# A change to a kernel

A Trainium2 kernel in raw Bass. Each change is traced through the code before it is run; then its result is given, and at the end why.

## The inputs

From the reference program:

~~~python
kernel_name = 'mk_adaln_d1_jaxref_r8_d61b3a'
_drawn_inputs = setup_inputs
def setup_inputs(seed: int=0):
    np.random.seed(seed)
    _w = jnp.asarray
    def _L0_attn_setup():
        import jax, jax.numpy as jnp
        import numpy as np
        INFTY_APPROX = 1e+30
        ROTARY_BASE = 10000.0
        ATTN_SCALE = 1.0 / 128.0
        def rope(x):
            T, D = (x.shape[-2], x.shape[-1])
            half = D // 2
            pos = jnp.arange(T, dtype=jnp.float32)[:, None]
            freqs = jnp.power(ROTARY_BASE, -jnp.arange(half, dtype=jnp.float32) / half)[None, :]
            rad = pos * freqs
            cos = jnp.cos(rad).astype(x.dtype)
            sin = jnp.sin(rad).astype(x.dtype)
            even, odd = jnp.split(x, 2, axis=-1)
            r_even = even * cos - odd * sin
            r_odd = even * sin + odd * cos
            return jnp.concatenate([r_even, r_odd], axis=-1)
        key = jax.random.key(seed)
        ks = jax.random.split(key, 5)
        B, T, M, H, D = (2, 256, 256, 16, 128)
        stddev = M ** (-0.5)
        return {'x': jax.random.normal(ks[0], (B, T, M), dtype=jnp.float32), 'wq': stddev * jax.random.normal(ks[1], (M, H, D), dtype=jnp.float32), 'wk': stddev * jax.random.normal(ks[2], (M, H, D), dtype=jnp.float32), 'wv': stddev * jax.random.normal(ks[3], (M, H, D), dtype=jnp.float32), 'wo': stddev * jax.random.normal(ks[4], (H, D, M), dtype=jnp.float32)}
    _L0_attn_in = _L0_attn_setup()
    def _L0_ffn_setup():
        import jax, jax.numpy as jnp
        import numpy as np
        B, S, H, E, K, I = (2, 128, 256, 32, 8, 96)
        key = jax.random.key(seed)
        ks = jax.random.split(key, 5)
        scaled = lambda k, shp, fan: jax.random.normal(k, shp, jnp.float32) * fan ** (-0.5)
        return {'hidden_states': jax.random.normal(ks[0], (B, S, H), jnp.float32), 'router_w': scaled(ks[1], (E, H), H), 'w_gate': scaled(ks[2], (E, H, I), H), 'w_up': scaled(ks[3], (E, H, I), H), 'w_down': scaled(ks[4], (E, I, H), I)}
    _L0_ffn_in = _L0_ffn_setup()
    _L0_c = _w((lambda *s: np.random.randn(*s).astype(np.float32) * 0.05)(4, 256))
    _L0_wmod = _w((lambda *s: np.random.randn(*s).astype(np.float32) * 0.05)(256, 6 * 256) * 256 ** (-0.5))
    _d = {'L0_attn_x': _L0_attn_in['x'], 'L0_attn_wq': _L0_attn_in['wq'], 'L0_attn_wk': _L0_attn_in['wk'], 'L0_attn_wv': _L0_attn_in['wv'], 'L0_attn_wo': _L0_attn_in['wo'], 'L0_ffn_router_w': _L0_ffn_in['router_w'], 'L0_ffn_w_gate': _L0_ffn_in['w_gate'], 'L0_ffn_w_up': _L0_ffn_in['w_up'], 'L0_ffn_w_down': _L0_ffn_in['w_down'], 'L0_c': _L0_c, 'L0_wmod': _L0_wmod}
    _x0 = _d['L0_attn_x']
    _d['L0_attn_x'] = jax.random.normal(jax.random.fold_in(jax.random.key(seed), 1), (4, 512, 256), dtype=_x0.dtype)
    del _x0
    return _d
def setup_inputs(seed=0):
    import zlib
    import numpy as np
    out = dict(_drawn_inputs(seed))
    spreads = {}
    factors = {'L0_attn_wq': 7.871, 'L0_attn_wk': 7.798}
    for name, (base, spread) in spreads.items():
        noise = np.random.default_rng([zlib.crc32(name.encode()), seed]).standard_normal(out[name].shape)
        drawn = base * np.exp(spread * noise) if base else spread * noise
        out[name] = jnp.asarray(drawn.astype(out[name].dtype))
    for name, factor in factors.items():
        out[name] = (out[name] * factor).astype(out[name].dtype)
    return out
~~~

## The kernel

This version passes the check below. Parts that the changes do not touch are left out, as marked.

~~~python
import numpy as np
import concourse.bass as bass
from concourse import mybir
from contextlib import ExitStack
F32 = mybir.dt.float32
F32R = mybir.dt.float32r
BF16 = mybir.dt.bfloat16
ALU = mybir.AluOpType
ACT = mybir.ActivationFunctionType
AX = mybir.AxisListType
P = 128
B, T, M = 4, 512, 256
H, D = 16, 128
E, I, TOPK = 32, 96, 8
N = B * T
NT = N // P
TB = T // P
C = M // P
HEADS = B * H
PAIRS = H // 2
PER_PAIR = 2 * B
LOOPS = PAIRS - 1
FIRST = 3
CH = E * I // P
STEPS = CH * B
GROUP = 3
PER_GROUP = GROUP * B
GROUPS = CH // GROUP
FIRST_STEP = PER_GROUP + 3
EPS = 1e-5
KS = 3 * E
QB = [3, 2, 1, 0]
SA, CA, GA, SB_, CB, GB = range(6)
AFTER_GATE = {9: 6, 10: 8, 11: 10}
AFTER_UP = {3: 0, 4: 1, 5: 2, 6: 3, 7: 4, 8: 5, 9: 7, 10: 9, 11: 11}
Y_CREDIT = 4
ADD_CREDIT = 1
def build(nc, x, xT, cT, wmod, rwT, rope, ident, identb, maskf, selb, wqk, wv, wo, wgu, wd, outT):
    ctx = ExitStack()
    with ctx:
        def sb(name, shape, dt=F32):
            return ctx.enter_context(nc.sbuf_tensor(name, shape, dt))
        def sem(name):
            return ctx.enter_context(nc.semaphore(name))
# ... lines 45 to 55 left out
        mod = sb("mod", [P, 6 * C, B])
# ... lines 57 to 68 left out
        def ab(name, shape, dt=F32):
            return att.enter_context(nc.sbuf_tensor(name, shape, dt))
# ... lines 71 to 115 left out
        PS = ctx.enter_context(nc.psum_tensor("PS", [P, 8, T], F32))
# ... lines 117 to 119 left out
        Op = PS[:, 6, :]
# ... lines 121 to 139 left out
        mod_ready = sem("mod_ready")
# ... lines 141 to 166 left out
        v_out = sem("v_out")
# ... lines 168 to 195 left out
        def reach(eng, s, v):
            if not isinstance(v, int) or v > 0:
                eng.wait_ge(s, v)
        def place(s):
            return (s % GROUP, s // GROUP) if s < PER_GROUP else ((s // B) % GROUP, s % B)
        def x1_bank(u):
            return (0, 1, 0, 1, 2, 3, 6, 7)[u]
        def h2_bank(i):
            return (0, 1, 4, 5, 5, 5, 5, 5)[i]
        def cols(b):
            return slice(b * T, (b + 1) * T)
        @block.sync
        def _(sp):
            def load_x(b):
                sp.dma_start(xn[:, b * TB:(b + 1) * TB, :], x[:, b * TB:(b + 1) * TB, :]).then_inc(ld_x[b], 16)
            load_x(0)
            sp.dma_start(c_sb[:, :, :], cT).then_inc(ld_c, 16)
# ... lines 213 to 249 left out
        def _(pe):
            def mm3(out, hi, lo, rhs_hi, rhs_lo, k, n):
                nc.tensor.matmul(out, hi, rhs_hi, start=(k == 0), stop=False)
                nc.tensor.matmul(out, hi, rhs_lo, start=False, stop=False)
                return nc.tensor.matmul(out, lo, rhs_hi, start=False, stop=(k == n - 1))
            def modulation(q0, q1):
                for q in range(q0, q1):
                    for c in range(C):
                        last = nc.tensor.matmul(Op[:, q * B:(q + 1) * B], wmod_sb[:, c, q * P:(q + 1) * P],
                                                c_silu[:, c, :], start=(c == 0), stop=(c == C - 1))
                last.then_inc(mod_done, 1)
            def turn_h(i, bank):
                b, c = divmod(i % (B * C), C)
                pe.wait_ge(normed_x, NT * (i // (B * C)) + (b + 1) * TB)
                for t in range(TB):
                    last = nc.tensor.transpose(PS[:, bank, t * P:(t + 1) * P],
                                               xn[:, b * TB + t, c * P:(c + 1) * P], id_f[:, :])
                last.then_inc(ln_turned, 1)
            def turn_x1(u):
                for i in range(2 * u, 2 * u + 2):
                    for c in range(C):
                        o = (i % 2) * M + c * P
                        last = nc.tensor.transpose(PS[:, x1_bank(u), o:o + P], accT[:, c, i * P:(i + 1) * P], id_f[:, :])
                last.then_inc(x1_turned, 1)
# ... lines 274 to 276 left out
            pe.wait_ge(ld_id, 16)
            for t in range(TB):
                pe.wait_ge(normed_x, t + 1)
                for c in range(C):
                    last = nc.tensor.transpose(PS[:, 4 + c, t * P:(t + 1) * P], xn[:, t, c * P:(c + 1) * P], id_f[:, :])
                    if t == TB - 1:
                        last.then_inc(ln_turned, 1)
            def proj_qk(j, b, k):
                for c in range(C):
                    last = mm3(QKp[:, k], qk_hi[:, j, c, k], qk_lo[:, j, c, k],
                               hT_hi[:, c, cols(b)], hT_lo[:, c, cols(b)], c, C)
                last.then_inc(qk_done, 1)
            def proj_v(b, half):
                for t in range(2):
                    tok = slice(b * T + (2 * half + t) * P, b * T + (2 * half + t + 1) * P)
                    for c in range(C):
                        last = mm3(VYp[:, t * 2 * D:(t + 1) * 2 * D], hT_hi[:, c, tok], hT_lo[:, c, tok],
                                   v_hi[:, c, :], v_lo[:, c, :], c, C)
                last.then_inc(v_done, 1)
            def attend_v(par, j, upar):
                for kt in range(TB):
                    last = nc.tensor.matmul(Op[:, kt * P:T], vals[:, upar, kt, j * D:(j + 1) * D],
                                            probT[:, par, kt, kt * P:T], start=(kt == 0), stop=(kt == TB - 1))
                last.then_inc(pv_done, 1)
            def proj_o(upar, c):
                for j in range(2):
                    last = mm3(VYp, o_hi[:, j, c * P:(c + 1) * P], o_lo[:, j, c * P:(c + 1) * P],
                               ao_hi[:, upar, j, :], ao_lo[:, upar, j, :], j, 2)
                last.then_inc(projected, 1)
            def head(base, s, last_heads=False):
                m = base + s
                par = s % 2
                def score(o):
                    qb = QB[o]
                    w = max(qb + 1, 2) * P
                    if o == 0:
                        pe.wait_ge(rot_lo_done, m * 2 + 2)
                    reach(pe, exped, m * 4 + (o - 1) if not isinstance(m, int) or m * 4 + o - 1 > 0 else 0)
                    q = slice(qb * P, (qb + 1) * P)
                    mm3(Sp[:, o % 2, 0:w], rot_hi[:, par, 0, q], rot_lo[:, par, 0, q],
                        rot_hi[:, par, 1, 0:w], rot_lo[:, par, 1, 0:w], 0, 1).then_inc(scored, 1)
                def turn(o):
                    qb = QB[o]
                    pe.wait_ge(scaled, m * 4 + (o + 1))
                    reach(pe, pt_out, m * 4 + (o - 1) if not isinstance(m, int) or m > 0 else o - 1)
                    for kt in range(qb + 1):
                        last = nc.tensor.transpose(Tp[:, o % 2, kt * P:(kt + 1) * P],
                                                   prob[:, qb, kt * P:(kt + 1) * P], id_f[:, :])
                    last.then_inc(turned, 1)
                def qk(hs, k):
                    if last_heads and hs >= HEADS:
                        return
                    nj, nb = hs % 2, hs % PER_PAIR // 2
                    if k == 0 and nb == 0:
                        pe.wait_ge(wlo_qk, pair * 2 + (hs // PER_PAIR * 2 + nj + 1))
                    if k == 0 and nj == 0 and isinstance(m, int) and hs < PER_PAIR:
                        pe.wait_ge(h_lo, (nb + 1) * C)
                    pe.wait_ge(roped, m * 2 + (2 * (hs - s) + k - 1))
                    proj_qk(nj, nb, k)
                pair = base_pair[0]
                if s in (1, 2) and isinstance(m, int):
                    i = (s + 1) * C
                    pe.wait_ge(v_out, s + 2)
                    turn_h(i, 7)
                if last_heads and s == HEADS - 1:
                    pe.wait_ge(added, HEADS - 4 + ADD_CREDIT)
                    pe.wait_ge(roped, 2 * HEADS)
                    turn_x1(0)
                    turn_x1(1)
                score(0)
                score(1)
                if s in (1, 2) and isinstance(m, int):
                    pe.wait_ge(h_ready, i + 1)
                    turn_h(i + 1, 7)
                qk(s + 1, 1)
                score(2)
                if last_heads and s == HEADS - 1:
                    for u in range(2, 4):
                        pe.wait_ge(x1_measured, u - 1)
                        pe.wait_ge(x1_copied, u - 1)
                        turn_x1(u)
                if not isinstance(m, int) or m >= 1:
                    pe.wait_ge(pt_out, m * 4)
                    pe.wait_ge(v_out, m + 1)
                    reach(pe, ao_lo_done, m - 1 if not isinstance(m, int) or m > 1 else 0)
                    if isinstance(m, int) and m == 1:
                        pe.wait_ge(mod_ready, 2)
                    attend_v(1 - par, (s - 1) % 2, ((s - 1) // 2) % 2)
                turn(0)
                score(3)
                if not last_heads or s < HEADS - 2:
                    v = (s + 2) % PER_PAIR
                    if v == 0:
                        pe.wait_ge(wlo_v, pair + ((s + 2) // PER_PAIR + 1))
                    if not isinstance(m, int) or m >= 3:
                        pe.wait_ge(added, m + (ADD_CREDIT - 2))
                    if isinstance(m, int) and m <= 2:
                        pe.wait_ge(h_lo, 2 * C)
                        pe.wait_ge(h_ready, (m + 2) * C)
                    if isinstance(m, int) and m == 2:
                        pe.wait_ge(h_lo, 3 * C)
                    pe.wait_ge(v_out, m + 2)
                    proj_v(v // 2, v % 2)
                turn(1)
                turn(2)
                qk(s + 2, 0)
                if not isinstance(m, int) or m >= 2:
                    y_stage(m - 2, s - 2, pair, last_heads)
                turn(3)
            def y_stage(y, s, pair, last_heads=False):
                if s % PER_PAIR == 0:
                    pe.wait_ge(wlo_o, s // PER_PAIR + 1 if isinstance(y, int) else pair + (s // PER_PAIR + 1))
                pe.wait_ge(ao_lo_done, y + (2 - s % 2))
                pe.wait_ge(added, y + ADD_CREDIT)
                pe.wait_ge(v_out, min(y + 5, HEADS) if isinstance(y, int) else y + 5)
                proj_o((s // 2) % 2, s % 2)
            base_pair = [0]
# ... lines 394 to 398 left out
            for i in range(C, 2 * C):
                pe.wait_ge(h_ready, i - 1)
                turn_h(i, 4 + i % 2)
            pe.wait_ge(wlo_v, 1)
            proj_v(0, 0)
# ... lines 404 to 407 left out
            modulation(2 * C, 6 * C)
            pe.wait_ge(v_out, 1)
            proj_v(0, 1)
            pe.wait_ge(h_ready, 2 * C)
            for m in range(FIRST):
                head(0, m)
            pe.wait_ge(h_lo, B * C)
            with pe.Fori(0, LOOPS) as p:
                base_pair[0] = p
                for s in range(FIRST, FIRST + PER_PAIR):
                    head(p * PER_PAIR, s)
            base_pair[0] = 0
            for s in range(FIRST + LOOPS * PER_PAIR, HEADS):
                head(0, s, last_heads=True)
            pe.wait_ge(pt_out, 4 * HEADS)
            pe.wait_ge(ao_lo_done, HEADS - 1)
# ... lines 424 to 431 left out
            def logits(half):
                pe.wait_ge(h2_ready, 2 * C * (half + 1))
                pe.wait_ge(ld_router, 16)
                for i in range(NT // 2):
                    tok = slice((half * NT // 2 + i) * P, (half * NT // 2 + i + 1) * P)
                    for c in range(C):
                        last = nc.tensor.matmul(PS[:, 5, i * E:(i + 1) * E], h2_f[:, c, tok], rw_sb[:, c, :],
                                                start=(c == 0), stop=(c == C - 1))
                last.then_inc(logits_done, 1)
            def turn_w(half):
                pe.wait_ge(w_split, half + 1)
                pe.wait_ge(ld_mask, 32)
                wps = PS[:, 5, :].bitcast(BF16)
                for i in range(NT // 2):
                    last = nc.tensor.transpose(wps[0:KS, i * P:(i + 1) * P],
                                               w_b[:, half * NT // 2 + i].rearrange("p s e -> p (s e)"), id_b[:, :])
                last.then_inc(wT_done, 1)
# ... lines 449 to 454 left out
            def gate_up(j, b, k, t):
                bank = (0 if k == 0 else 2) + t % 2
                for c in range(C):
                    last = mm3(PS[:, bank], gu_hi[:, j, c, k], gu_lo[:, j, c, k],
                               hT_hi[:, c, cols(b)], hT_lo[:, c, cols(b)], c, C)
                return last
            def down(j, par):
                for c in range(C):
                    last = mm3(PS[:, 6 + c], d_hi[:, j, c * P:(c + 1) * P], d_lo[:, j, c * P:(c + 1) * P],
                               hv_hi[:, par], hv_lo[:, par], 0, 1)
                last.then_inc(down_done, 1)
# ... lines 466 to 481 left out
            def step(base, s, grp):
                t = base + s
                j, b = place(s)
                if b == 0:
                    pe.wait_ge(wlo_e, grp + (s // B + 1) if isinstance(base, int) else grp * GROUP + (s // B + 1))
                reach(pe, sil_done, t - 1)
                gate_up(j, b, 0, s).then_inc(g_done, 1)
                select(base, s, grp)
                pe.wait_ge(hv_done, t - 1)
                gate_up(j, b, 1, s).then_inc(u_done, 1)
                down_stage(t - 1, s - 1)
            def down_stage(t, s):
                pe.wait_ge(hv_lo_done, t + 1)
                reach(pe, y_added, t)
                down(place(s)[0], s % 2)
            def weigh(u):
                if u == 0:
                    pe.wait_ge(ld_sel, 16)
                select(0, u, 0)
                if u == 1:
                    pe.wait_ge(x1_copied, NT // 2)
                if u > 0:
                    down_stage(u - 1, u - 1)
            def turn_h2_late(i):
                reach(pe, h2_ready, i if i > 2 * C else 0)
                turn_h(B * C + i, h2_bank(i))
# ... lines 508 to 547 left out
        def _(act):
            act.wait_ge(ld_c, 16)
            nc.scalar.activation(c_silu[:, :, :], c_sb[:, :, :], ACT.Silu).then_inc(silu_c, 1)
            def split_qk(j, n, used):
                act.wait_ge(ld_qk, n)
                reach(act, qk_done, used)
                nc.scalar.activation(qk_hi[:, j], raw_qk[:, j], ACT.Copy).then_inc(whi_qk, 1)
            def split_v(n, used):
                act.wait_ge(ld_v, n)
                reach(act, v_done, used)
                nc.scalar.activation(v_hi[:, :, :], raw_v[:, :, :], ACT.Copy).then_inc(whi_v, 1)
            def split_o(n, used):
                act.wait_ge(ld_o, n)
                reach(act, projected, used)
                nc.scalar.activation(o_hi[:, :, :], raw_o[:, :, :], ACT.Copy).then_inc(whi_o, 1)
            def h_high(b):
                for c in range(C):
                    i = b * C + c
                    act.wait_ge(h_ready, i + 1)
                    nc.scalar.activation(hT_hi[:, c, cols(b)], h_f[:, i % 4], ACT.Copy).then_inc(h_hi, 1)
            def deviation(n, t0, t1):
                act.wait_ge(var_ready, n)
                nc.scalar.activation(std[:, t0:t1], std[:, t0:t1], ACT.Sqrt).then_inc(std_ready, 1)
            deviation(1, 0, TB)
            act.wait_ge(ld_qk, 32)
            nc.scalar.activation(qk_hi[:, 0], raw_qk[:, 0], ACT.Copy).then_inc(whi_qk, 1)
            h_high(0)
            nc.scalar.activation(qk_hi[:, 1], raw_qk[:, 1], ACT.Copy).then_inc(whi_qk, 1)
            split_v(16, 0)
            deviation(2, TB, NT)
            def split_e(j, n, used):
                act.wait_ge(ld_e[j], n)
                reach(act, down_done, used)
                nc.scalar.activation(gu_hi[:, j], raw_gu[:, j], ACT.Copy)
                nc.scalar.activation(d_hi[:, j], raw_d[:, j], ACT.Copy).then_inc(whi_e, 1)
            def v_copy(v, s):
                act.wait_ge(v_done, v + 1)
                if not isinstance(v, int) or v >= 4:
                    act.wait_ge(pv_done, v - (2 + s % 2))
                nc.scalar.activation(vals[:, (s // 2) % 2, 2 * (s % 2):2 * (s % 2) + 2, :],
                                     VYp.rearrange("p (t d) -> p t d", t=2), ACT.Copy).then_inc(v_out, 1)
            def head(base, s, pair, last_heads=False):
                m = base + s
                par = s % 2
                def exp(o):
                    qb = QB[o]
                    w = (qb + 1) * P
                    act.wait_ge(maxed, m * 4 + (o + 1))
                    reach(act, turned, m * 4 + (o - 3) if not isinstance(m, int) or m > 0 else 0)
                    nc.scalar.activation(prob[:, qb, 0:w], Sp[:, o % 2, 0:w], ACT.Exp, bias=negmax[:, par, o:o + 1],
                                         scale=-1.0, accum_out=rowsum[:, par, o:o + 1]).then_inc(exped, 1)
                def pt_copy(o):
                    qb = QB[o]
                    act.wait_ge(turned, m * 4 + (o + 1))
                    reach(act, pv_done, m - 1 if not isinstance(m, int) or m > 1 else 0)
                    nc.scalar.activation(probT[:, par, 0:qb + 1, qb * P:(qb + 1) * P],
                                         Tp[:, o % 2, 0:(qb + 1) * P].rearrange("p (k q) -> p k q", q=P),
                                         ACT.Copy).then_inc(pt_out, 1)
                if not last_heads:
                    nl = s // PER_PAIR
                    r = s % PER_PAIR
                    if r == 6:
                        split_v(pair * 16 + 16 * (nl + 2), pair * 8 + 8 * (nl + 1))
                        split_qk(0, pair * 32 + 32 * (nl + 2), pair * 16 + (16 * nl + 14))
                    if r == 7:
                        split_qk(1, pair * 32 + 32 * (nl + 2), pair * 16 + (16 * nl + 16))
                if s % PER_PAIR == 2:
                    nl = s // PER_PAIR
                    split_o(pair * 16 + 16 * (nl + 1), pair * 8 + (8 * nl + Y_CREDIT))
                more = not last_heads or s < HEADS - 1
                if isinstance(m, int) and m in (1, 2):
                    h_high(m + 1)
                exp(0)
                if last_heads and s == HEADS - 1:
                    copy_x1(0)
                    copy_x1(1)
                exp(1)
                if more:
                    rot_high(m + 1, s + 1, 0)
                exp(2)
                if not isinstance(m, int) or m >= 1:
                    out_high(m - 1, s - 1)
                pt_copy(0)
                if last_heads and s == HEADS - 1:
                    copy_x1(2)
                    copy_x1(3)
                if more:
                    rot_high(m + 1, s + 1, 1)
                exp(3)
                if not last_heads or s < HEADS - 2:
                    v_copy(m + 2, s + 2)
                if last_heads and s == HEADS - 1:
                    deviation(3, 0, NT // 2)
                pt_copy(1)
                pt_copy(2)
                pt_copy(3)
                if last_heads and s == HEADS - 2:
                    act.wait_ge(qk_done, 2 * HEADS)
                    act.wait_ge(v_done, HEADS)
                    act.wait_ge(wlo_o, PAIRS)
                    split_e(0, 32, 0)
                    split_e(1, 32, 0)
                if last_heads and s == HEADS - 1:
                    split_e(2, 32, 0)
            def copy_x1(u):
                act.wait_ge(x1_measured, u + 1)
                nc.scalar.activation(xn[:, 2 * u:2 * u + 2, :],
                                     PS[:, x1_bank(u)].rearrange("p (t m) -> p t m", t=2),
                                     ACT.Copy).then_inc(x1_copied, 1)
            def rot_high(h, s, k):
                act.wait_ge(rotated, h * 2 + (k + 1))
                reach(act, scored, h * 4 - 4 if not isinstance(h, int) or h > 1 else 0)
                nc.scalar.activation(rot_hi[:, s % 2, k], rot_f[:, k], ACT.Copy).then_inc(rot_hi_done, 1)
            def out_high(h, s):
                act.wait_ge(pv_done, h + 1)
                act.wait_ge(projected, h + (Y_CREDIT - 2 - s % 2))
                nc.scalar.activation(ao_hi[:, (s // 2) % 2, s % 2, :], Op, ACT.Copy).then_inc(ao_hi_done, 1)
            v_copy(0, 0)
            rot_high(0, 0, 0)
            rot_high(0, 0, 1)
            v_copy(1, 1)
            h_high(1)
            for m in range(FIRST):
                head(0, m, 0)
            with act.Fori(0, LOOPS) as p:
                for s in range(FIRST, FIRST + PER_PAIR):
                    head(p * PER_PAIR, s, p)
            for s in range(FIRST + LOOPS * PER_PAIR, HEADS):
                head(0, s, 0, last_heads=True)
            out_high(HEADS - 1, HEADS - 1)
            def modulate(i):
                b, c = divmod(i, C)
                act.wait_ge(ln_turned, B * C + i + 1)
                nc.scalar.activation(h2_f[:, c, cols(b)], PS[:, h2_bank(i)], ACT.Identity,
                                     bias=mod[:, SB_ * C + c, b:b + 1],
                                     scale=mod[:, CB * C + c, b:b + 1]).then_inc(h2_ready, 1)
            def high2(i):
                b, c = divmod(i, C)
                act.wait_ge(h2_ready, i + 1)
                nc.scalar.activation(hT_hi[:, c, cols(b)], h2_f[:, c, cols(b)], ACT.Copy).then_inc(h_hi, 1)
            def router_exp(half):
                act.wait_ge(shifted, half + 1)
                t = slice(half * NT // 2, (half + 1) * NT // 2)
                nc.scalar.activation(ex[:, t, :], logit[:, t, :], ACT.Exp).then_inc(ex_done, 1)
            def silu(t, s):
                act.wait_ge(g_done, t + 1)
                reach(act, silw_done, t - 1)
                nc.scalar.activation(sil[:, s % 2], PS[:, s % 2], ACT.Silu).then_inc(sil_done, 1)
            def high(t, s):
                act.wait_ge(hv_done, t + 1)
                reach(act, down_done, t - 1)
                nc.scalar.activation(hv_hi[:, s % 2], hv[:, s % 2], ACT.Copy).then_inc(hv_hi_done, 1)
            def step(base, s, grp, end=False):
                t = base + s
                silu(t, s)
                high(t, s)
                q = s // B + 2
                if s >= PER_GROUP and s % B == 1 and not (end and q >= CH):
                    split_e(q % GROUP, grp * 32 + 32 * (q // GROUP + 1), base + (s - 1))
            for i in range(C):
                modulate(i)
            for i in range(C):
                high2(i)
            copy_x1(4)
            copy_x1(5)
            for i in range(C, 2 * C):
                modulate(i)
            for i in range(C, 2 * C):
                high2(i)
# ... lines 717 to 746 left out
        def _(dve):
            chain = [0]
            def settle(ins):
                chain[0] += 1
                ins.then_inc(dve_step, 1)
                dve.wait_ge(dve_step, chain[0])
            def measure(t, src):
                return nc.vector.bn_stats(stats[:, t, :], src)
            def variances(t0, t1):
                for t in range(t0, t1):
                    last = nc.vector.bn_aggr(meanvar[:, t, :], stats[:, t, :])
                settle(last)
                nc.vector.tensor_scalar(std[:, t0:t1], meanvar[:, t0:t1, 1], EPS, None, ALU.add).then_inc(var_ready, 1)
            def inverses(n, t0, t1):
                dve.wait_ge(std_ready, n)
                settle(nc.vector.reciprocal(rstd[:, t0:t1], std[:, t0:t1]))
            def norm(t0, t1):
                for t in range(t0, t1):
                    nc.vector.tensor_scalar(xn[:, t, :], xn[:, t, :], meanvar[:, t, 0:1], rstd[:, t:t + 1],
                                            ALU.subtract, ALU.mult).then_inc(normed_x, 1)
            def modulate(i):
                b, c = divmod(i, C)
                dve.wait_ge(ln_turned, i + 1)
                reach(dve, h_lo, i - 3)
                bank = 4 + i % 2 if i < 2 * C else 7
                nc.vector.tensor_scalar(h_f[:, i % 4], PS[:, bank], mod[:, CA * C + c, b:b + 1],
                                        mod[:, SA * C + c, b:b + 1], ALU.mult, ALU.add).then_inc(h_ready, 1)
            def batch_stats(b):
                dve.wait_ge(ld_x[b], 16)
                for t in range(b * TB, (b + 1) * TB):
                    last = measure(t, xn[:, t, :])
                return last
            settle(batch_stats(0))
            variances(0, TB)
            dve.wait_ge(mod_done, 1)
            settle(nc.vector.tensor_copy(mod[:, 0:2 * C, :], Op[:, 0:2 * C * B].rearrange("p (q b) -> p q b", b=B)))
            nc.vector.tensor_scalar(mod[:, CA * C:(CA + 1) * C, :], mod[:, CA * C:(CA + 1) * C, :], 1.0, None,
                                    ALU.add).then_inc(mod_ready, 1)
            inverses(1, 0, TB)
            norm(0, TB)
            dve.wait_ge(mod_ready, 1)
            batch_stats(1)
            for i in range(C):
                modulate(i)
            for b in range(2, B):
                last = batch_stats(b)
            settle(last)
            variances(TB, NT)
            inverses(2, TB, NT)
            norm(TB, 2 * TB)
            def rope_cos(h, s, k):
                dve.wait_ge(qk_done, h * 2 + (k + 1))
                reach(dve, rotated, h * 2 + (k - 1) if not isinstance(h, int) or h > 0 else 0)
                nc.vector.tensor_tensor(cosx[:, k], QKp[:, k], rope_sb[:, k], ALU.mult)
            def rope_sin(h, s, k):
                nc.vector.tensor_tensor(sinx[0:64, k], QKp[64:128, k], rope_sb[64:128, 2 + k], ALU.mult)
                nc.vector.tensor_tensor(sinx[64:128, k], QKp[0:64, k], rope_sb[0:64, 2 + k],
                                        ALU.mult).then_inc(roped, 1)
            def out_low(h, s):
                dve.wait_ge(ao_hi_done, h + 1)
                u, j = (s // 2) % 2, s % 2
                nc.vector.tensor_tensor(ao_lo[:, u, j, :], Op, ao_hi[:, u, j, :].bitcast(F32),
                                        ALU.subtract).then_inc(ao_lo_done, 1)
            def add_y(y, s):
                b, c = (s // 2) % B, s % 2
                dve.wait_ge(projected, y + (1 + Y_CREDIT))
                nc.vector.scalar_tensor_tensor(accT[:, c, cols(b)], VYp, gate[:, 0, c, b:b + 1], accT[:, c, cols(b)],
                                               ALU.mult, ALU.add).then_inc(added, 1)
            def measure_x1(u):
                dve.wait_ge(x1_turned, u + 1)
                for t in range(2 * u, 2 * u + 2):
                    last = measure(t, PS[:, x1_bank(u), (t % 2) * M:(t % 2 + 1) * M])
                last.then_inc(x1_measured, 1)
            def head(base, s, last_heads=False):
                m = base + s
                par = s % 2
                def row_max(o):
                    w = (QB[o] + 1) * P
                    dve.wait_ge(scored, m * 4 + (o + 1))
                    dve.nop(nofuse=True)
                    nc.vector.tensor_tensor_reduce(Sp[:, o % 2, 0:w], Sp[:, o % 2, 0:w], mask[:, T - w:T], -1.0, 3e38,
                                                   ALU.add, ALU.min, negmax[:, par, o:o + 1]).then_inc(maxed, 1)
                def scale(o):
                    qb = QB[o]
                    w = (qb + 1) * P
                    dve.wait_ge(exped, m * 4 + (o + 1))
                    nc.vector.reciprocal(rinv[:, par, o:o + 1], rowsum[:, par, o:o + 1]).then_inc(inverted, 1)
                    dve.wait_ge(inverted, m * 4 + (o + 1))
                    nc.vector.tensor_scalar(prob[:, qb, 0:w], prob[:, qb, 0:w], rinv[:, par, o:o + 1], None,
                                            ALU.mult).then_inc(scaled, 1)
                more = not last_heads or s < HEADS - 1
                if not isinstance(m, int) or m >= 3:
                    add_y(m - 3, s - 3)
                first_norm = isinstance(m, int) and m in (1, 2)
                if first_norm:
                    modulate((m + 1) * C)
                if last_heads and s == HEADS - 1:
                    for u in range(2):
                        measure_x1(u)
                row_max(0)
                if first_norm:
                    modulate((m + 1) * C + 1)
                row_max(1)
                scale(0)
                row_max(2)
                if last_heads and s == HEADS - 1:
                    for u in range(2, 4):
                        measure_x1(u)
                if more:
                    rope_cos(m + 1, s + 1, 1)
                    rope_sin(m + 1, s + 1, 1)
                scale(1)
                scale(2)
                row_max(3)
                if not isinstance(m, int) or m >= 1:
                    out_low(m - 1, s - 1)
                if last_heads and s == HEADS - 1:
                    dve.wait_ge(x1_measured, NT // 4)
                    variances(0, NT // 2)
                scale(3)
                if not last_heads or s < HEADS - 2:
                    rope_cos(m + 2, s + 2, 0)
                    rope_sin(m + 2, s + 2, 0)
            dve.sem_inc(added, ADD_CREDIT)
            dve.wait_ge(ld_rope, 16)
            for k in range(2):
                rope_cos(0, 0, k)
                rope_sin(0, 0, k)
            for i in range(C, 2 * C):
                modulate(i)
            rope_cos(1, 1, 0)
            rope_sin(1, 1, 0)
            norm(2 * TB, 3 * TB)
            dve.wait_ge(ld_mask, 32)
            head(0, 0)
            norm(3 * TB, NT)
            dve.wait_ge(mod_done, 2)
            settle(nc.vector.tensor_copy(mod[:, 2 * C:6 * C, :],
                                         Op[:, 2 * C * B:6 * C * B].rearrange("p (q b) -> p q b", b=B)))
            nc.vector.tensor_scalar(mod[:, CB * C:(CB + 1) * C, :], mod[:, CB * C:(CB + 1) * C, :], 1.0, None, ALU.add)
            for n, s in enumerate((GA, GB)):
                g = mod[:, s * C:(s + 1) * C, :]
                nc.vector.tensor_scalar(gsign[:, n], g, 0.0, 2.0, ALU.is_ge, ALU.mult)
                last = nc.vector.tensor_scalar(gabs[:, n], g, -1.0, None, ALU.mult)
            settle(last)
            settle(nc.vector.tensor_scalar(gsign[:, :], gsign[:, :], -1.0, None, ALU.add))
            for n, s in enumerate((GA, GB)):
                last = nc.vector.tensor_tensor(gabs[:, n], gabs[:, n], mod[:, s * C:(s + 1) * C, :], ALU.max)
            settle(last)
            settle(nc.vector.tensor_scalar(gabs[:, :], gabs[:, :], 0.25, None, ALU.max))
            nc.vector.tensor_tensor(gate[:, :], gabs[:, :], gsign[:, :], ALU.mult).then_inc(mod_ready, 1)
            for m in range(1, FIRST):
                head(0, m)
            dve.wait_ge(mod_ready, 2)
            dve.wait_ge(ld_acc, 16)
            with dve.Fori(0, LOOPS) as p:
                for s in range(FIRST, FIRST + PER_PAIR):
                    head(p * PER_PAIR, s)
            for s in range(FIRST + LOOPS * PER_PAIR, HEADS):
                head(0, s, last_heads=True)
            add_y(HEADS - 3, HEADS - 3)
            inverses(3, 0, NT // 2)
            dve.wait_ge(x1_copied, NT // 4)
            norm(0, NT // 2)
            out_low(HEADS - 1, HEADS - 1)
            add_y(HEADS - 2, HEADS - 2)
            measure_x1(4)
            measure_x1(5)
            add_y(HEADS - 1, HEADS - 1)
            def router_shift(half):
                dve.wait_ge(logits_done, half + 1)
                t = slice(half * NT // 2, (half + 1) * NT // 2)
                lg = PS[:, 5, 0:NT // 2 * E].rearrange("p (i e) -> p i e", e=E)
                settle(nc.vector.tensor_reduce(lmax[:, t], lg, AX.X, ALU.max))
                nc.vector.tensor_tensor(logit[:, t, :], lg, lmax[:, t].unsqueeze(2).to_broadcast([P, NT // 2, E]),
                                        ALU.subtract).then_inc(shifted, 1)
            def router_top(half):
                dve.wait_ge(ex_done, half + 1)
                t = slice(half * NT // 2, (half + 1) * NT // 2)
                for i in range(half * NT // 2, (half + 1) * NT // 2):
                    last = nc.vector.max(top[:, i, :], ex[:, i, :])
                settle(last)
                for i in range(half * NT // 2, (half + 1) * NT // 2):
                    last = nc.vector.match_replace(out=rest[:, i, :], in_to_replace=top[:, i, :],
                                                   in_values=ex[:, i, :], imm_value=0.0)
                settle(last)
                settle(nc.vector.tensor_tensor(w_f[:, t, :], ex[:, t, :], rest[:, t, :], ALU.subtract))
                settle(nc.vector.tensor_reduce(wsum[:, t], w_f[:, t, :], AX.X, ALU.add))
                settle(nc.vector.reciprocal(winv[:, t], wsum[:, t]))
            def router_weights(half):
                t = slice(half * NT // 2, (half + 1) * NT // 2)
                settle(nc.vector.tensor_tensor(w_f[:, t, :], w_f[:, t, :],
                                               winv[:, t].unsqueeze(2).to_broadcast([P, NT // 2, E]), ALU.mult))
                settle(nc.vector.tensor_copy(w_b[:, t, 0, :], w_f[:, t, :]))
                settle(nc.vector.tensor_tensor(w_r[:, t, :], w_f[:, t, :], w_b[:, t, 0, :], ALU.subtract))
                settle(nc.vector.tensor_copy(w_b[:, t, 1, :], w_r[:, t, :]))
                nc.vector.tensor_tensor(w_b[:, t, 2, :], w_r[:, t, :], w_b[:, t, 1, :],
                                        ALU.subtract).then_inc(w_split, 1)
            def router_out(half):
                dve.wait_ge(wT_done, half + 1)
                nc.vector.tensor_copy(wT_b[:, half * N // 2:(half + 1) * N // 2],
                                      PS[0:KS, 5, :].bitcast(BF16)).then_inc(wT_ready, 1)
            def times_weight(t, s):
                dve.wait_ge(sil_done, t + 1)
                dve.wait_ge(wb_done, t + 1)
                nc.vector.tensor_tensor(silw[:, s % 2], PS[:, 4 + s % 2], sil[:, s % 2], ALU.mult).then_inc(silw_done, 1)
            def times_up(t, s):
                dve.wait_ge(u_done, t + 1)
                dve.wait_ge(silw_done, t + 1)
                dve.wait_ge(hv_lo_done, t - 1)
                nc.vector.tensor_tensor(hv[:, s % 2], PS[:, 2 + s % 2], silw[:, s % 2], ALU.mult).then_inc(hv_done, 1)
            def up_first(t):
                dve.wait_ge(sil_done, t + 1)
                dve.wait_ge(u_done, t + 1)
                nc.vector.tensor_tensor(h_f[:, t % 4], PS[:, 2 + t % 2], sil[:, t % 2], ALU.mult).then_inc(silw_done, 1)
            def weight_after(t):
                dve.wait_ge(silw_done, t + 1)
                dve.wait_ge(wb_done, t + 1)
                reach(dve, hv_lo_done, t - 1)
                nc.vector.tensor_tensor(hv[:, t % 2], PS[:, 4], h_f[:, t % 4], ALU.mult).then_inc(hv_done, 1)
            def add_down(t, s):
                b = place(s)[1]
                dve.wait_ge(down_done, t + 1)
                for c in range(C):
                    last = nc.vector.scalar_tensor_tensor(accT[:, c, cols(b)], PS[:, 6 + c], gate[:, 1, c, b:b + 1],
                                                          accT[:, c, cols(b)], ALU.mult, ALU.add)
                last.then_inc(y_added, 1)
            def step(base, s):
                t = base + s
                times_weight(t, s)
                times_up(t, s)
                add_down(t - 1, s - 1)
            def finish(u):
                weight_after(u)
                if u > 0:
                    add_down(u - 1, u - 1)
# ... lines 983 to 992 left out
            for t in range(2, PER_GROUP):
# ... lines 994 to 1002 left out
                if t == 3:
                    inverses(4, NT // 2, NT)
                    dve.wait_ge(x1_copied, NT // 2)
                    norm(NT // 2, NT - TB)
                if t == 4:
                    norm(NT - TB, NT)
                if t == 6:
                    router_top(1)
# ... lines 1011 to 1021 left out
        def _(pool):
            def low(dst, src, hi):
                return nc.gpsimd.tensor_tensor(dst, src, hi.bitcast(F32), ALU.subtract)
            def low_qk(j, n):
                pool.wait_ge(whi_qk, n)
                low(qk_lo[:, j], raw_qk[:, j], qk_hi[:, j]).then_inc(wlo_qk, 1)
            def low_v(n):
                pool.wait_ge(whi_v, n)
                low(v_lo[:, :, :], raw_v[:, :, :], v_hi[:, :, :]).then_inc(wlo_v, 1)
            def low_o(n):
                pool.wait_ge(whi_o, n)
                low(o_lo[:, :, :], raw_o[:, :, :], o_hi[:, :, :]).then_inc(wlo_o, 1)
            def h_low(b, r=0):
                for c in range(C):
                    i = b * C + c
                    pool.wait_ge(h_hi, B * C * r + i + 1)
                    src = h_f[:, i % 4] if r == 0 else h2_f[:, c, cols(b)]
                    low(hT_lo[:, c, cols(b)], src, hT_hi[:, c, cols(b)]).then_inc(h_lo, 1)
            low_qk(0, 1)
            h_low(0)
            low_v(1)
            def rotate(h, s, k):
                pool.wait_ge(roped, h * 2 + (k + 1))
                nc.gpsimd.tensor_tensor(rot_f[:, k], cosx[:, k], sinx[:, k], ALU.add).then_inc(rotated, 1)
                pool.wait_ge(rot_hi_done, h * 2 + (k + 1))
                low(rot_lo[:, s % 2, k], rot_f[:, k], rot_hi[:, s % 2, k]).then_inc(rot_lo_done, 1)
            def head(base, s, pair, last_heads=False):
                m = base + s
                nl = s // PER_PAIR
                r = s % PER_PAIR
                if not last_heads:
                    if r == 6:
                        low_v(pair + (nl + 2))
                        low_qk(0, pair * 2 + (2 * nl + 3))
                    if r == 7:
                        low_qk(1, pair * 2 + (2 * nl + 4))
                if r == 2:
                    low_o(pair + (nl + 1))
                if isinstance(m, int) and m in (1, 2):
                    h_low(m + 1)
                if not last_heads or s < HEADS - 1:
                    rotate(m + 1, s + 1, 1)
                if not last_heads or s < HEADS - 2:
                    rotate(m + 2, s + 2, 0)
            low_qk(1, 2)
            rotate(0, 0, 0)
            rotate(0, 0, 1)
            h_low(1)
            rotate(1, 1, 0)
            for m in range(FIRST):
                head(0, m, 0)
            with pool.Fori(0, LOOPS) as p:
                for s in range(FIRST, FIRST + PER_PAIR):
                    head(p * PER_PAIR, s, p)
            for s in range(FIRST + LOOPS * PER_PAIR, HEADS):
                head(0, s, 0, last_heads=True)
            def low_e(j, n):
                pool.wait_ge(whi_e, n)
                low(gu_lo[:, j], raw_gu[:, j], gu_hi[:, j])
                low(d_lo[:, j], raw_d[:, j], d_hi[:, j]).then_inc(wlo_e, 1)
            def hv_low(t, s):
                pool.wait_ge(hv_hi_done, t + 1)
                low(hv_lo[:, s % 2], hv[:, s % 2], hv_hi[:, s % 2]).then_inc(hv_lo_done, 1)
            def step(base, s, grp, end=False):
                t = base + s
                hv_low(t, s)
                q = s // B + 2
                if s % B == 1 and not (end and q >= CH):
                    low_e(q % GROUP, grp * GROUP + (q + 1))
            for q in range(GROUP):
# ... lines 1092 to 1111 left out
def kernel(L0_attn_x, L0_attn_wq, L0_attn_wk, L0_attn_wv, L0_attn_wo, L0_ffn_router_w,
# ... lines 1113 to 1119 left out
    def halves(w):
        return w.reshape(C, P, -1).transpose(1, 0, 2)
# ... lines 1122 to 1125 left out
    cos2, sin2 = np.concatenate([cos, cos]), np.concatenate([sin, -sin])
    scale = np.float32(1.0 / D)
    bf = mybir.dt.np(BF16)
    q_i, k_i = np.arange(P)[:, None], np.arange(P)[None, :]
    qk = np.stack([wq, wk], 0).reshape(2, C, P, PAIRS, 2, D)
    gu = np.stack([wg, wu], 0).transpose(0, 2, 1, 3).reshape(2, C, P, CH, P)
    arrays = {
# ... lines 1133 to 1136 left out
        "rwT": halves(rw.T),
        "rope": np.stack([cos2 * scale, cos2, sin2 * scale, sin2], 1),
        "ident": np.eye(P, dtype=np.float32),
        "identb": np.eye(P).astype(bf),
        "maskf": np.concatenate([np.zeros((P, T - P)), np.where(q_i < k_i, -1e30, 0.0)], 1).astype(np.float32),
        "selb": np.tile(np.repeat(np.eye(E), I, axis=1), (3, 1)).astype(bf),
# ... lines 1143 to 1150 left out
    aps = [nc.dram_tensor(k, v.shape, mybir.dt.from_np(v.dtype), kind="ExternalInput").ap() for k, v in arrays.items()]
    outT = nc.dram_tensor("outT", (P, C, N), F32, kind="ExternalOutput").ap()
# ... lines 1153 to 1157 left out
~~~

## The check

Each version is built for the chip and then run in the instruction-level simulator with its race detector on. The run must end, and the outputs must be finite and agree with the reference within bounds. A version can fail by a data race, a semaphore race, a deadlock, NaN or inf, wrong values, a read of memory that it has not written, or a refusal by the build. The simulator fills memory that was never written with NaN and refuses most reads of bytes that still belong to an earlier tile.

## Change 1, to the kernel above

~~~diff
--- before.py
+++ after.py
@@ -334,10 +334,6 @@
                     pe.wait_ge(roped, m * 2 + (2 * (hs - s) + k - 1))
                     proj_qk(nj, nb, k)
                 pair = base_pair[0]
-                if s in (1, 2) and isinstance(m, int):
-                    i = (s + 1) * C
-                    pe.wait_ge(v_out, s + 2)
-                    turn_h(i, 7)
                 if last_heads and s == HEADS - 1:
                     pe.wait_ge(added, HEADS - 4 + ADD_CREDIT)
                     pe.wait_ge(roped, 2 * HEADS)
@@ -346,10 +342,14 @@
                 score(0)
                 score(1)
                 if s in (1, 2) and isinstance(m, int):
+                    i = (s + 1) * C
+                    pe.wait_ge(v_out, s + 2)
+                    turn_h(i, 7)
+                qk(s + 1, 1)
+                score(2)
+                if s in (1, 2) and isinstance(m, int):
                     pe.wait_ge(h_ready, i + 1)
                     turn_h(i + 1, 7)
-                qk(s + 1, 1)
-                score(2)
                 if last_heads and s == HEADS - 1:
                     for u in range(2, 4):
                         pe.wait_ge(x1_measured, u - 1)
@@ -603,20 +603,10 @@
                     nc.scalar.activation(probT[:, par, 0:qb + 1, qb * P:(qb + 1) * P],
                                          Tp[:, o % 2, 0:(qb + 1) * P].rearrange("p (k q) -> p k q", q=P),
                                          ACT.Copy).then_inc(pt_out, 1)
-                if not last_heads:
-                    nl = s // PER_PAIR
-                    r = s % PER_PAIR
-                    if r == 6:
-                        split_v(pair * 16 + 16 * (nl + 2), pair * 8 + 8 * (nl + 1))
-                        split_qk(0, pair * 32 + 32 * (nl + 2), pair * 16 + (16 * nl + 14))
-                    if r == 7:
-                        split_qk(1, pair * 32 + 32 * (nl + 2), pair * 16 + (16 * nl + 16))
                 if s % PER_PAIR == 2:
                     nl = s // PER_PAIR
                     split_o(pair * 16 + 16 * (nl + 1), pair * 8 + (8 * nl + Y_CREDIT))
                 more = not last_heads or s < HEADS - 1
-                if isinstance(m, int) and m in (1, 2):
-                    h_high(m + 1)
                 exp(0)
                 if last_heads and s == HEADS - 1:
                     copy_x1(0)
@@ -625,15 +615,17 @@
                 if more:
                     rot_high(m + 1, s + 1, 0)
                 exp(2)
+                if isinstance(m, int) and m in (1, 2):
+                    h_high(m + 1)
                 if not isinstance(m, int) or m >= 1:
                     out_high(m - 1, s - 1)
                 pt_copy(0)
                 if last_heads and s == HEADS - 1:
                     copy_x1(2)
                     copy_x1(3)
+                exp(3)
                 if more:
                     rot_high(m + 1, s + 1, 1)
-                exp(3)
                 if not last_heads or s < HEADS - 2:
                     v_copy(m + 2, s + 2)
                 if last_heads and s == HEADS - 1:
@@ -641,6 +633,14 @@
                 pt_copy(1)
                 pt_copy(2)
                 pt_copy(3)
+                if not last_heads:
+                    nl = s // PER_PAIR
+                    r = s % PER_PAIR
+                    if r == 5:
+                        split_v(pair * 16 + 16 * (nl + 2), pair * 8 + 8 * (nl + 1))
+                        split_qk(0, pair * 32 + 32 * (nl + 2), pair * 16 + (16 * nl + 14))
+                    if r == 6:
+                        split_qk(1, pair * 32 + 32 * (nl + 2), pair * 16 + (16 * nl + 16))
                 if last_heads and s == HEADS - 2:
                     act.wait_ge(qk_done, 2 * HEADS)
                     act.wait_ge(v_done, HEADS)
@@ -835,20 +835,22 @@
                     nc.vector.tensor_scalar(prob[:, qb, 0:w], prob[:, qb, 0:w], rinv[:, par, o:o + 1], None,
                                             ALU.mult).then_inc(scaled, 1)
                 more = not last_heads or s < HEADS - 1
-                if not isinstance(m, int) or m >= 3:
-                    add_y(m - 3, s - 3)
                 first_norm = isinstance(m, int) and m in (1, 2)
-                if first_norm:
-                    modulate((m + 1) * C)
                 if last_heads and s == HEADS - 1:
                     for u in range(2):
                         measure_x1(u)
                 row_max(0)
+                row_max(1)
+                if first_norm:
+                    modulate((m + 1) * C)
+                if not isinstance(m, int) or m >= 3:
+                    add_y(m - 3, s - 3)
+                scale(0)
+                row_max(2)
                 if first_norm:
                     modulate((m + 1) * C + 1)
-                row_max(1)
-                scale(0)
-                row_max(2)
+                if isinstance(m, int) and m == 1:
+                    norm(3 * TB, NT)
                 if last_heads and s == HEADS - 1:
                     for u in range(2, 4):
                         measure_x1(u)
@@ -879,10 +881,12 @@
             norm(2 * TB, 3 * TB)
             dve.wait_ge(ld_mask, 32)
             head(0, 0)
-            norm(3 * TB, NT)
             dve.wait_ge(mod_done, 2)
-            settle(nc.vector.tensor_copy(mod[:, 2 * C:6 * C, :],
-                                         Op[:, 2 * C * B:6 * C * B].rearrange("p (q b) -> p q b", b=B)))
+            nc.vector.tensor_copy(mod[:, 2 * C:6 * C, :],
+                                         Op[:, 2 * C * B:6 * C * B].rearrange("p (q b) -> p q b", b=B)).then_inc(mod_ready, 1)
+            for m in range(1, FIRST):
+                head(0, m)
+            dve.wait_ge(mod_ready, 2)
             nc.vector.tensor_scalar(mod[:, CB * C:(CB + 1) * C, :], mod[:, CB * C:(CB + 1) * C, :], 1.0, None, ALU.add)
             for n, s in enumerate((GA, GB)):
                 g = mod[:, s * C:(s + 1) * C, :]
@@ -895,9 +899,7 @@
             settle(last)
             settle(nc.vector.tensor_scalar(gabs[:, :], gabs[:, :], 0.25, None, ALU.max))
             nc.vector.tensor_tensor(gate[:, :], gabs[:, :], gsign[:, :], ALU.mult).then_inc(mod_ready, 1)
-            for m in range(1, FIRST):
-                head(0, m)
-            dve.wait_ge(mod_ready, 2)
+            dve.wait_ge(mod_ready, 3)
             dve.wait_ge(ld_acc, 16)
             with dve.Fori(0, LOOPS) as p:
                 for s in range(FIRST, FIRST + PER_PAIR):
@@ -1040,29 +1042,34 @@
             low_qk(0, 1)
             h_low(0)
             low_v(1)
-            def rotate(h, s, k):
+            def rotate_add(h, k):
                 pool.wait_ge(roped, h * 2 + (k + 1))
                 nc.gpsimd.tensor_tensor(rot_f[:, k], cosx[:, k], sinx[:, k], ALU.add).then_inc(rotated, 1)
+            def rotate_low(h, s, k):
                 pool.wait_ge(rot_hi_done, h * 2 + (k + 1))
                 low(rot_lo[:, s % 2, k], rot_f[:, k], rot_hi[:, s % 2, k]).then_inc(rot_lo_done, 1)
+            def rotate(h, s, k):
+                rotate_add(h, k)
+                rotate_low(h, s, k)
             def head(base, s, pair, last_heads=False):
                 m = base + s
                 nl = s // PER_PAIR
                 r = s % PER_PAIR
-                if not last_heads:
-                    if r == 6:
-                        low_v(pair + (nl + 2))
-                        low_qk(0, pair * 2 + (2 * nl + 3))
-                    if r == 7:
-                        low_qk(1, pair * 2 + (2 * nl + 4))
                 if r == 2:
                     low_o(pair + (nl + 1))
+                if not last_heads or s < HEADS - 1:
+                    rotate(m + 1, s + 1, 1)
                 if isinstance(m, int) and m in (1, 2):
                     h_low(m + 1)
-                if not last_heads or s < HEADS - 1:
-                    rotate(m + 1, s + 1, 1)
                 if not last_heads or s < HEADS - 2:
-                    rotate(m + 2, s + 2, 0)
+                    rotate_add(m + 2, 0)
+                    if r == 5 and not last_heads:
+                        low_v(pair + (nl + 2))
+                    if r == 6 and not last_heads:
+                        low_qk(1, pair * 2 + (2 * nl + 4))
+                    rotate_low(m + 2, s + 2, 0)
+                    if r == 5 and not last_heads:
+                        low_qk(0, pair * 2 + (2 * nl + 3))
             low_qk(1, 2)
             rotate(0, 0, 0)
             rotate(0, 0, 1)
~~~

### Trace

1. Hunks in order.
 - PE head: `turn_h(i, 7)` moves behind `score(1)`, `turn_h(i + 1, 7)` behind `score(2)`. Bank 7, `ln_turned`, `v_out`, `h_ready`.
 - ACT head: `h_high` moves behind `exp(2)`; `rot_high(.., 1)` behind `exp(3)`; the v/qk splits move from the start of r = 6, 7 to the end of r = 5, 6.
 - DVE head: `modulate`, `add_y` and `norm(3 * TB, NT)` move; `accT`, `h_f`, `xn`, `added`, `normed_x`.
 - DVE setup: the `mod` copy increments `mod_ready` itself (to 2), the gate work follows heads 1 and 2, and the final wait is 3.
 - Pool: `rotate` is divided; `low_v` and `low_qk` move to r = 5 and 6; `h_low` follows `rotate(.., 1)`.

2. Bank 7 at m = 1. `turn_h(4, 7)` waits `v_out` 3, which is `v_copy(2)` in ACT head 0, so V block 2 is out. DVE `modulate(4)` waits `ln_turned` 5. `turn_h(5, 7)` waits `h_ready` 5, so `modulate(4)` has read. `proj_v` in head 1 writes VYp behind `h_ready >= (m + 2) * C` = 6. At m = 2: `v_out` 4, then `h_ready` 7, then 8. VYp's definition is left out; if it is bank 7, these waits cover each reuse.

3. Do PE and DVE lock in head 1? PE: score0, score1, turn_h4, qk(2,1), score2, turn_h5, attend, turn0, score3. DVE: row_max0, row_max1, modulate4, scale0, row_max2, modulate5, norm, rope. `score(2)` needs exped 5, and exp(0) needs only row_max(0). row_max(2) needs score(2), which precedes turn_h5; modulate5 needs turn_h5, which needs only modulate4. Every edge goes back to something earlier, so there is no cycle. ACT's `h_high(2)` after exp(2) waits `h_ready` 5 and 6, reached without pt_copy or exp(3).

4. h_f slots: `reach(dve, h_lo, i - 3)` asks 1, 2, 3, 4 for i = 4..7. Pool's `h_low(0)` and `h_low(1)` before the heads give 4. The later `h_low(2)` is therefore not needed by modulate. PE needs h_lo 6 in head 2 (`proj_v(2, 0)` and qk(4,0)). Pool gives it in head 1 after `rotate(2, 2, 1)`, which waits for ACT's `rot_high(2, 2, 1)` after exp(3) of head 1. exp(3) needs score(3), preceded in PE by no h_lo wait above 4. Closed. h_lo 8 comes from Pool head 2 before the PE loop wait.

5. norm(3TB, NT): `turn_h(4)` asks normed_x 12, reached by `norm(2 * TB, 3 * TB)` before head 0. `turn_h(6)` in head 2 asks 16; the norm sits in DVE head 1. Its rstd and meanvar were settled earlier.

6. mod_ready. Value 1 is the early modulation, 2 the copy from Op. PE's `attend_v` at m = 1 waits 2 before overwriting Op, which is exactly the copy's completion. Heads 1 and 2 use only `mod` rows 0:2C through modulate, and the copy writes 2C:6C. DVE waits 2 before the in-place add on CB, so that read-after-write has a semaphore. `gate` is first read by add_y at m = 3, after the wait for 3. Both increments come from DVE in order, and the two later `settle` chains keep program order.

7. add_y(m-3) after row_max(1). It waits projected m+2, from y_stage(m-3) in PE head m-1. PE's next bank-7 writer, `proj_v` of head m, waits added m-1, which is this add (credit 1 plus m-2). It lies behind score(3), while the add needs only score(1). ACT's reads of VYp are separated too: y_stage waits v_out y+5. At s = 63, PE waits added 61 before score(0): that is y = 59, done in DVE head 62, so moving add_y(60) later does not block. `turn_x1(2)` and (3) read batch 1, last written at y = 59; add_y(60) writes batch 2. y_stage(61) at the end asks 62, which add_y(60) gives.

8. rot_high(m+1, 1) after exp(3). Could exp(3) depend on it? row_max(3) follows rope(m+1, 1), whose rotated wait is 2(m+1), given by the add of (m, 1) in Pool head m-1. PE's score(3) waits exped and turn(0). None needs rot_hi of head m+1. PE's score(0) of m+1 waits rot_lo_done 2m+4, produced afterwards. Buffer reuse keeps `reach(act, scored, h * 4 - 4)`.

9. Splits one head earlier. At r = 5 with p = 0, v_done 8 is `proj_v` of v = 7, issued in PE head 5 and already awaited by v_copy(7). `split_qk(0)` waits qk_done 14: (6,1) is count 14, from qk(s+1, 1) at s = 5. At r = 6, qk_done 16 is (7,1), issued in head 6. So no weight is overwritten while in use. Middle trip p = 3: 38 and 40 shift by 16 per pair for qk (62, 64) and by 8 per pair for v (32), with the same positions. Last trip p = 6, s = 5, 6: heads 53, 54, for pair 7. Heads 59 to 63 have r = 3 to 7 with last_heads, no split. Correction: the figures 38 and 40 have no meaning; only 62, 64 and 32 are the thresholds at p = 3.

10. Pool order around them. Head 5: rotate_add(7,0), low_v (ACT end of head 5), rotate_low(7,0) (ACT head 6 after exp(1)), low_qk(0). ACT head 6 needs rotated for (7,0), already given before low_v. PE head 6 asks wlo_v 2 at proj_v(8) and wlo_qk 3 at qk(8,0), both after those scores. Head 6: rotate_add(8,0) needs roped 17, from qk(8,0), from wlo_qk 3 in Pool head 5; then low_qk(1) needs whi_qk 4 at ACT head 6's end, whose pt_copy(3) needs PE turn(3), after qk(8,0) and y_stage(4). PE asks wlo_qk 4 only at qk(9,0) in head 7. No cycle.

11. The low after the add waits through rotated, then rot_hi_done, so the read is fenced, as the Trainium skill's GPSIMD page asks between Pool instructions where cores differ.

12. The sync loads (left out) decide when ld_v and ld_qk rise. The relative order low_v, low_qk(0), low_qk(1), low_o is unchanged, and each reload has most of a pair's time behind it. Those gates cannot be checked further on the printed lines. No new operand, tile or engine placement appears, so the build has nothing new to refuse.

13. Weighing: the riskiest new access is PE's attend_v over Op after the mod copy; `pe.wait_ge(mod_ready, 2)` matched with the copy's `then_inc` closes it. Second is `split_qk(0)` at r = 5, closed by qk_done 14. No fault was found; the forecast is that it passes, with the unseen sync gates as the remainder.

Verdict before the run: it passes the check (chance of passing: 87 in 100).

### Result

The version passed the check.

## Why change 1 passed

A near version deadlocked:

~~~text
DeadlockException: Deadlock detected!
simulate(): machine quiescent with 23 timeline(s) still parked — deadlock:
  core 0 I-1635: parked on SemWait { wait: SyncWait { sync_type: semaphore, id: 148, ant_name: Some("pt_out"), wait_mode: sem_ge_imm, wait_value: Some(250), wait_reg: None }, receive_overhead_ns: 29 }
  core 0 I-3605: parked on SemWait { wait: SyncWait { sync_type: semaphore, id: 139, ant_name: Some("rotated"), wait_mode: sem_ge_imm, wait_value: Some(128), wait_reg: None }, receive_overhead_ns: 4 }
[cut]
~~~

From that version to this one:

~~~diff
--- before.py
+++ after.py
@@ -1064,10 +1064,10 @@
                 if not last_heads or s < HEADS - 2:
                     rotate_add(m + 2, 0)
-                    if r == 5:
+                    if r == 5 and not last_heads:
                         low_v(pair + (nl + 2))
-                    if r == 6:
+                    if r == 6 and not last_heads:
                         low_qk(1, pair * 2 + (2 * nl + 4))
                     rotate_low(m + 2, s + 2, 0)
-                    if r == 5:
+                    if r == 5 and not last_heads:
                         low_qk(0, pair * 2 + (2 * nl + 3))
             low_qk(1, 2)
~~~

The version is most easily broken in Pool's last heads. `low_v` now sits inside `if not last_heads or s < HEADS - 2:`, which is still true at s = 61, where r = 5.

ACT splits V once before the heads and once per loop trip (s = 5, seven trips), so `whi_v` ends at 8. The near version's `if r == 5:` calls `low_v(pair + (nl + 2))` at s = 61 with pair 0 and nl 7: a wait for 9 that no increment meets.

Pool stops after `rotate_add(63, 0)`, which had raised `rotated` to 127. ACT's `rot_high(63, 63, 1)` in head 62 needs 128, the value parked in the message. It stands before `pt_copy(1)`, so `pt_out` stays at 249, and PE's `turn(3)` of head 62 waits for 250, the other printed value. The message gives no engine names, so matching its two waits to these calls is likely, but both numbers agree.

`if r == 5 and not last_heads:` removes the wait, as ACT's `if not last_heads:` removes the split. The r = 6 guard is inert: s = 62 already fails `s < HEADS - 2`.

The rule, that a wait needs a matching number of increments, comes from the code and the message. Inside the loop the splits keep their thresholds: `qk_done` 14 and 16 and `v_done` 8 are reached in heads 5, 6 and 5.

The trace in hindsight. The forecast was right. Steps 9 and 10 decided it, but step 9 looked at the last heads only for ACT's splits, and step 10 stopped at heads 5 to 7. Pool's `not last_heads` guards at s = 61 were never tested, so the likeliest break was not closed.

Step 3, "which needs only modulate4": `turn_h(5, 7)` also waits `normed_x` 12 and follows `score(2)` on PE. Step 3, "exp(0) needs only row_max(0)": at m = 1 it also waits `turned` 1. Step 6, "the two later `settle` chains": there are four `settle` calls before the `gate` write.

Steps 2 and 7 rested on VYp's unprinted bank; step 12 guessed at the loads. The pass settles the load gates and the order of heads 1 and 2 for the simulator only; a chip run is not run.

To carry over. When a wait for a periodic reload is moved under another condition in a software-pipelined loop, evaluate that condition in the peeled last heads and compare the wait's value with the total number of increments its producer makes.
